# A change to a kernel

A Trainium2 kernel in raw Bass. Each change is traced through the code before it is run; then its result is given, and at the end why.

## The inputs

The reference program's inputs, by name, type and shape:

~~~text
x: float32 [32, 64, 1024]
itok_B_0_15: int32 [32]
itok_B_3_7: int32 [32]
L0_cond_weights: float32 [16, 64, 64]
L0_ffn_weight: float32 [1024, 1024]
L0_ffn_lora_A: float32 [8, 1024, 16]
L0_ffn_lora_B: float32 [8, 16, 1024]
L0_ffn_gw1: float32 [32, 1024]
L0_ffn_gb1: float32 [32]
L0_ffn_ln_gamma: float32 [32]
L0_ffn_ln_beta: float32 [32]
L0_ffn_gw2: float32 [8, 32]
L0_ffn_gb2: float32 [8]
L1_cond_weight: float32 [8, 1024, 1024]
L1_ffn_w_gate: float32 [2752, 1024]
L1_ffn_w_up: float32 [2752, 1024]
L1_ffn_w_down: float32 [1024, 2752]
~~~

## The kernel

This version passes the check below. Parts that the changes do not touch are left out, as marked.

~~~python
from contextlib import ExitStack
import concourse.bass as bass
from concourse import mybir
F32 = mybir.dt.float32
F16 = mybir.dt.float16
I8 = mybir.dt.int8
I32 = mybir.dt.int32
U8 = mybir.dt.uint8
I16 = mybir.dt.int16
ALU = mybir.AluOpType
ACT = mybir.ActivationFunctionType
X = mybir.AxisListType.X
ds = bass.ds
P = 128
NB, SEQ, D = 32, 64, 1024
NTOK = NB * SEQ
NT = NTOK // P
KC = D // P
H = D // 2
E, R, GH = 8, 16, 32
ER = E * R
CAPACITY = 3 * NTOK // E
NADP = 8
NSLOT = (NB + NADP) // 2
INNER = 2752
IC = (INNER + P - 1) // P
LAST = INNER - (IC - 1) * P
GRP = 512
HALF = GRP // 2
NP = IC // 2
NG = NTOK // GRP
TPG = GRP // P
READ_DUMMY, WRITE_DUMMY, SECOND_DUMMY = NB, NB + 2, NB + 3
ACT_COLS = (NB + 4) * SEQ
# ... lines 35 to 42 left out
QT = NT // 4
# ... lines 44 to 47 left out
NPIECE = 24
NBUF = 6
PIECE = -(-INNER * D // P * 2 // NPIECE)
F_PERM, F_COND, F_READ, F_WRITE, F_SECOND, F_RANK, F_ADP, F_CUM, F_USED, F_NEXT = 0, 32, 64, 84, 104, 124, 144, 152, 160, 161
# ... lines 52 to 54 left out
STEPS = ((1, 0, 0, True), (3, 3, 2, True), (4, 4, 1, True), (5, 5, 3, True),
         (0, 1, 0, False), (6, 2, 2, False), (2, 6, 3, False))
def build_program(nc, x, adapter_id, cond_id, cond_w, w0, lora_a, lora_b, gw1, gb1, ln_g, ln_b, gw2, gb2,
                  w1, w_gate, w_up, w_down, out):
    ctx = ExitStack()
    with ctx:
        def sb(name, shape, dt):
            return ctx.enter_context(nc.sbuf_tensor(name, shape, dt))
        def sem(name):
            return ctx.enter_context(nc.semaphore(name))
        w1s_dram = nc.dram_tensor("w1s_scratch", [NADP, KC, P, 2 * D], F16, kind="Internal").ap()
        x1_dram = nc.dram_tensor("x1_scratch", [NTOK, D], F32, kind="Internal").ap()
        wa_dram = nc.dram_tensor("wa_scratch", [NP, P, 2, 7 * H], F16, kind="Internal").ap()
        wb_dram = nc.dram_tensor("wb_scratch", [7, P, NP, H], F16, kind="Internal").ap()
        act_t = sb("act_t", [P, 2, KC, ACT_COLS], F16)
# ... lines 70 to 89 left out
        lora_a_nat = view(region_q, 56, [KC, E, R], F32)
        lora_b_nat = x1_nat[1]
        lb = view(region_q, 60, [2, D], F16)
        w0_t = view(region_w, 0, [KC, 2, KC, P], F16)
        cond_bd = view(region_w, 32, [NT, P], F32)
        tmp = view(region_w, 40, [NT, ER + GH], F32)
        ag = view(region_w, 50, [2, KC, ER + GH], F16)
        gate_prod = view(region_w, 55, [QT, E, GH], F32)
        hid2 = view(region_w, 59, [NT, GH], F32)
        tmpw = view(region_w, 64, [NT, E, R], F32)
        w1_t = region_w[:, 0:64 * 1024].bitcast(F16).rearrange("p (b s k o) -> p b s k o", b=2, s=2, k=KC)
        z_nat = [view(region_q, 58 + 4 * i, [D], F32) for i in range(2)]
        stat_in = [view(region_w, 64, [PIECE], F32), view(region_w, 72, [PIECE], F32), view(region_q, 32, [PIECE], F32),
                   view(region_q, 48, [PIECE], F32), view(region_q, 8, [PIECE], F32), view(region_q, 40, [PIECE], F32)]
        stat_gate = [view(region_w, 64 + 8 * i, [PIECE_G], F32) for i in range(2)]
        wq_gate = [view(region_q, 16, [D], F32), view(region_q, 0, [D], F32)]
        wq_up = [view(region_q, 20, [D], F32), view(region_q, 4, [D], F32)]
        wq_down = [view(region_q, 24, [D], F32), view(region_q, 44, [D], F32)]
        wd = view(region_q, 8, [8, H], F16)
        wa = [view(region_q, 28 + 8 * i, [8, H], F16) for i in range(2)]
        gate_s = [view(region_q, 48, [GRP], F32), view(region_w, 77, [GRP], F32)]
        st = [view(region_q, 50 + 8 * i, [8, HALF], F32) for i in range(2)]
        ring = [view(region_q, 14 * i, [2 * 7 * H], F16) for i in range(2)]
        ring_a = [r.rearrange("p (h o k c) -> p h o k c", h=2, o=7, k=KC // 2) for r in ring]
        ring_b = [r[:, 0:NP * H].rearrange("p (t d) -> p t d", t=NP) for r in ring]
        p1_s, u2_s, c22_s, c12_s, c21_s = [view(region_q, 28 + 2 * i, [GRP], F32) for i in range(5)]
        dp1, du2, du5 = [[view(region_q, 28 + 2 * (3 * i + j), [H], F32) for i in range(2)] for j in range(3)]
        t32 = view(region_q, 40, [4, HALF], F32)
        z32 = view(region_q, 44, [2, GRP], F32)
# ... lines 119 to 132 left out
        stat = sb("stat", [P, NPIECE], F32)
        tick = sb("tick", [1, NPIECE // 2], F32)
# ... lines 135 to 153 left out
        hid = view(region_w, 74.0, [NT, GH], F32)
        row = view(region_w, 76.0, [8, NT], F32)
        gts = view(region_w, 77.0, [6, NT, E], F32)
        cnt = sb("cnt", [P, 2, E], F32)
        okay = sb("okay", [P, 2, E], F32)
        pair = [ctx.enter_context(nc.psum_tensor(f"pair{i}", [P, D], F32)) for i in range(4)]
        def q_bank(ic, kind):
            return bank16((6, 7, 6 if isinstance(ic, int) and ic < 2 else 4)[kind])
        ix_ps = pair[0]
        def bank16(i):
            return pair[i // 2][:, (i % 2) * H:(i % 2 + 1) * H].bitcast(F16)
# ... lines 165 to 198 left out
        counted = sem("counted")
        tmpw_transposed = sem("tmpw_transposed")
        tmpw_high = sem("tmpw_high")
        tmpw_low = sem("tmpw_low")
        acc_released = sem("acc_released")
        main_done = sem("main_done")
        x1_transposed = sem("x1_transposed")
        x1_high = sem("x1_high")
        x1_low = sem("x1_low")
        x1_stored = [sem(f"x1_stored{i}") for i in range(2)]
# ... lines 209 to 214 stand in the diff
        stat_step = sem("stat_step")
        mean_done = sem("mean_done")
        scales_ready = sem("scales_ready")
        z_done = sem("z_done")
        z_copied_a = sem("z_copied_a")
        z_copied_v = sem("z_copied_v")
        z_transposed = sem("z_transposed")
        z_high = sem("z_high")
        z_low = sem("z_low")
        wq_loaded = [sem(f"wq_loaded{i}") for i in range(6)]
# ... lines 225 to 227 left out
        zeroed = sem("zeroed")
        q_turned = [sem(f"q_turned{i}") for i in range(3)]
        q_out = [sem(f"q_out{i}") for i in range(3)]
# ... lines 231 to 236 left out
        gu_done = sem("gu_done")
        gate_scaled = sem("gate_scaled")
        prod_done = sem("prod_done")
# ... lines 240 to 274 left out
        def wait_if(eng, sem, n):
            if not isinstance(n, int) or n > 0:
                eng.wait_ge(sem, n)
# ... lines 278 to 282 left out
        def chunked(a):
            return a.rearrange("p (k c) -> p k c", k=KC)
        def field(eng, at, i, hi, least=0):
            return eng.value_load(ixi[0:1, ds(at + i, 1)], min_val=least, max_val=hi)
        wd_view = w_down.rearrange("(t p) i -> p t i", p=P)
        def load_q(eng, p, h, n, last=False):
            rows, cols = ((IC - 1) * P, LAST) if last else ((p + h * NP) * P, P)
            for kind, src in enumerate((w_gate, w_up)):
                if not isinstance(p, int) or n >= 2:
                    eng.wait_ge(q_turned[kind], n - 1)
                eng.dma_start((wq_gate, wq_up)[kind][h][0:cols, :], src[ds(rows, cols), :])\
                   .then_inc(wq_loaded[2 * kind + h], 16)
            if not isinstance(p, int) or n >= 2:
                eng.wait_ge(q_turned[2], n - 1)
            eng.dma_start(wq_down[h].rearrange("p (t i) -> p t i", t=KC)[:, :, 0:cols],
                          wd_view[:, :, ds((p + h * NP - 1) * P + P, cols)]).then_inc(wq_loaded[4 + h], 16)
        def store_wa(eng, p, h, n):
            eng.wait_ge(wa_ready, n + 1)
            eng.dma_start(wa_dram[ds(p, 1), :, h].rearrange("a p n -> (a p) n"),
                          wa[h][:, 1:8, :].rearrange("p a b -> p (a b)")).then_inc(wa_stored[h], 16)
# ... lines 303 to 306 left out
        def bank(s, i):
            return pair[2 * s + i // 2][:, (i % 2) * H:(i % 2 + 1) * H]
        NPREP0 = KC
# ... lines 310 to 312 left out
        def piece_size(p):
            last = NPIECE // 2 - 1
            return PIECE if p % (last + 1) < last else INNER * D // P - last * PIECE
# ... lines 316 to 321 left out
        def _(sp):
# ... lines 323 to 328 left out
            def load_pair(dst, done, t):
                b0 = field(sp, F_PERM, 2 * t, NB - 1)
                b1 = field(sp, F_PERM, 2 * t + 1, NB - 1)
                sp.dma_start(dst[0:SEQ, :], x_rows[ds(b0 * SEQ, SEQ), :]).then_inc(done, 16)
                sp.dma_start(dst[SEQ:P, :], x_rows[ds(b1 * SEQ, SEQ), :]).then_inc(done, 16)
# ... lines 334 to 337 left out
            def load_gate(p, s, dst):
                wait_if(sp, gate_summed, p - 1)
                sp.dma_start(dst[s], gate_flat[:, ds(p * PIECE_G, PIECE_G)]).then_inc(gate_loaded[s], 16)
# ... lines 341 to 346 left out
            for k in range(KC):
# ... lines 348 to 359 left out
            for t in range(4, NT):
# ... lines 361 to 365 left out
            for t in range(2):
                sp.wait_ge(y_done, NT)
                load_pair(x_nat[t], x_loaded[t], t)
            for o in range(4, KC):
# ... lines 370 to 377 left out
            def layer0(i):
                for s in range(2):
                    t = 2 * i + s
                    sp.wait_ge(acc_released, t - 1)
# ... lines 382 to 388 left out
                    with sp.If(used > i):
# ... lines 390 to 394 left out
            for i in range(6, NT // 2):
                layer0(i)
            for p in GATE_PIECES[NT - 1]:
                load_gate(p, p % 2, stat_gate)
            sp.wait_ge(main_done, NT)
            used = field(sp, F_USED, 0, NADP)
            for r in range(1, NADP):
                before = field(sp, F_CUM, r - 2, NSLOT, least=1) if r >= 2 else None
                with sp.If(used > r):
# ... lines 404 to 420 left out
            load_q(sp, NP - 1, 0, IC - 2)
            store_wa(sp, NP - 2, 0, IC - 4)
            load_q(sp, NP - 1, 1, IC - 1, last=True)
            store_wb(sp, NP - 2)
            store_wa(sp, NP - 2, 1, IC - 3)
            store_wb(sp, NP - 1)
            def load_products(q, o):
                wait_if(sp, step_done, q - 1)
                sp.dma_start(ring_b[(q + 1) % 2], wb_dram[o]).then_inc(step_loaded[(q + 1) % 2], 16)
# ... lines 430 to 447 left out
            sp.wait_ge(wb_stored, 16 * NP)
            for kind in range(3):
                sp.wait_ge(q_turned[kind], IC)
            for s in range(2):
                sp.wait_ge(x1_stored[s], 16 * NT // 2)
            for g in range(NG):
                q0 = 18 * g
                if g == 0:
                    load_products(0, STEPS[0][1])
                load_products(q0 + 1, STEPS[1][1])
# ... lines 458 to 465 stand in the diff
                        for h in range(2):
                            sp.wait_ge(wa_stored[h], 16 * NP)
                    load_unit(q0 + 7, 0, 0)
                for tp in range(2):
                    store_out(g, tp, out12_done, 2 * g + tp + 1)
                if g < NG - 1:
                    load_unit(q0 + 8, 1, 1)
                for tp in range(2):
                    store_out(g, tp + 2, out21_done, 2 * g + tp + 1)
                if g < NG - 1:
                    with sp.Fori(1, NP // 2) as i:
                        for s in range(2):
                            load_unit(q0 + 7 + 2 * i + s, 2 * i + s, s)
                    load_unit(q0 + 7 + NP - 1, NP - 1, 0)
                    load_products(q0 + 18, STEPS[0][1])
# ... lines 481 to 483 left out
        def _(pool):
# ... lines 485 to 509 left out
            pool.memset(act_t[:, :, :, NTOK:ACT_COLS], 0.0).then_inc(consts_ready, 1)
            flat = [w.rearrange("a b -> (a b)").rearrange("(p n) -> p n", p=P) for w in (w_up, w_down)]
            def load_piece(p):
                n, at_p = piece_size(p), p % (NPIECE // 2) * PIECE
                wait_if(pool, stat_done, p - NBUF + 1)
                pool.dma_start(stat_in[p % NBUF][:, 0:n], flat[p // (NPIECE // 2)][:, at_p:at_p + n])\
                    .then_inc(stat_loaded[p % NBUF], 16)
            pool.wait_ge(stat_summed, 1)
            for k in range(NPIECE // 2):
                ahead = field(pool, F_NEXT, k, NADP - 1)
                pool.wait_ge(w1_loaded, ahead * 16 + 16)
                pool.tensor_tensor(tick[:, k:k + 1], ones[0:1, 0:1], ones[0:1, 0:1], ALU.mult)
                if k > 0:
                    pool.wait_ge(z_done, k)
                if k == 1:
                    pool.wait_ge(x1_transposed, NT)
                    pool.wait_ge(acc_released, NT)
                    for s in range(2):
# ... lines 528 to 533 stand in the diff
                    .then_inc(inter_low, 1)
            for g in range(1, NG):
                with pool.Fori(0, NP // 2) as i:
                    for s in range(2):
                        low_inter(g, 2 * i + s, s)
                low_inter(g, NP - 1, 0)
        @block.tensor
        def _(pe):
            def transpose8(dst, src, idn):
                for k in range(KC):
                    mm = pe.transpose(dst[:, k * P:(k + 1) * P], src[:, k * P:(k + 1) * P], idn[:, :])
                return mm
            def prep(r, slot, loads, p, free):
                pe.wait_ge(w_loaded[slot], loads)
                wait_if(pe, w_low, free)
                transpose8(pair[p], w_nat[slot], ident).then_inc(w_transposed, 1)
            def ix_sum(dst, lhs, rhs):
                return pe.matmul(dst, lhs, rhs, start=True, stop=True)
# ... lines 552 to 580 left out
            for k in range(KC):
                mm = pe.transpose(pair[2][:, k * GH:(k + 1) * GH], gw1_nat[0:GH, k * P:(k + 1) * P],
                                  ident[0:GH, 0:GH])
            mm.then_inc(gw1_transposed, 1)
            for r in range(2, 4):
                prep_w0(r)
            def mix(t, slot, s, loads):
# ... lines 588 to 590 left out
                for k in range(KC):
                    mm = pe.matmul(pair[s][:, k * P:(k + 1) * P], mix_nat[slot][:, k * P:(k + 1) * P],
                                   at(cond_bd, t), start=True, stop=True)
                mm.then_inc(y_done, 1)
            def gate(t, s):
                pe.wait_ge(y_low, t + 1)
                wait_if(pe, tmp_copied, t - 1)
                dst = pair[2][:, s * H:s * H + ER + GH]
                n = 0
                for k in range(KC):
                    for a, b in ((0, 0), (0, 1), (1, 0)):
                        mm = pe.matmul(dst, act_t[:, a, k, ds(t * P, P)], ag[:, b, k, :],
                                       start=(n == 0), stop=(n == 3 * KC - 1))
                        n += 1
                mm.then_inc(tmp_done, 1)
# ... lines 606 to 624 left out
            gate(NT - 1, 1)
            def main(t, s, q):
                if q == 0 and s < 3:
                    wait_if(pe, acc_released, t - 1)
                for k in (2 * q, 2 * q + 1):
                    for a, b in ((0, 0), (0, 1), (1, 0)):
                        for h in range(2):
                            pe.matmul(pair[s][:, h * H:(h + 1) * H], act_t[:, a, k, ds(t * P, P)],
                                      w0_t[:, 4 * h:4 * h + 4, b, k, :],
                                      start=(k == 0 and a + b == 0), stop=False)
            def lora(t, s):
                for a, b in ((0, 0), (0, 1), (1, 0)):
                    for h in range(2):
                        mm = pe.matmul(pair[s][:, h * H:(h + 1) * H], tmpw_t[:, a, ds(t * P, P)],
                                       lb[:, b, h * H:(h + 1) * H], start=False, stop=(a == 1))
                mm.then_inc(main_done, 1)
            def turn_x1(t, s):
                pe.wait_ge(acc_released, t + 1)
                wait_if(pe, x1_low, t)
                transpose8(pair[2], x1_nat[s], ident).then_inc(x1_transposed, 1)
            pe.wait_ge(y_low, NT)
# ... lines 646 to 650 left out
            pe.wait_ge(tmp_copied, NT)
            pe.matmul(pair[2][:, 0:2 * E], ones[:, :], cnt[:, :, :].rearrange("p a b -> p (a b)"),
                      start=True, stop=True).then_inc(counted, 1)
            def turn_tmpw(half):
                for t in range(8 * half, 8 * half + 8):
                    mm = pe.transpose(pair[2][:, (t % 8) * P:(t % 8 + 1) * P],
                                      tmpw[:, t, :, :].rearrange("p a b -> p (a b)"), ident[:, :])
                mm.then_inc(tmpw_transposed, 1)
# ... lines 659 to 681 left out
                    main(t, s, 0)
                    turn_x1(t - 1, 1 - s)
                    for q in range(1, 4):
                        main(t, s, q)
                    lora(t, s)
            with loop(pe, 2, NT // 2) as i:
                layer0(i)
            def slot_fields(k):
                return field(pe, F_RANK, k, NADP - 1), field(pe, F_READ, k, NB * SEQ)
            def linear(k, s, fields=None):
# ... lines 692 to 698 stand in the diff
                buf = (rank + 1) % 2
                n = 0
                for c in range(KC):
                    for a, b in ((0, 0), (0, 1), (1, 0)):
                        for h in range(2):
                            mm = pe.matmul(pair[s][:, h * H:(h + 1) * H], act_t[:, a, c, ds(at, P)],
                                           w1_t[:, ds(buf, 1), b, c, h * H:(h + 1) * H].rearrange("p x o -> p (x o)"),
                                           start=(n == 0), stop=(n == 3 * KC - 1))
                        n += 1
                mm.then_inc(z_done, 1)
            def linear_t(k, s):
                pe.wait_ge(z_copied_a, k + 1)
                pe.wait_ge(z_copied_v, k + 1)
                pe.wait_ge(x1_low, NT) if isinstance(k, int) and k == 0 else wait_if(pe, z_low, k)
                transpose8(pair[2], z_nat[s], ident).then_inc(z_transposed, 1)
            pe.wait_ge(consts_ready, 9)
            def layer1(i):
                linear(2 * i + 1, 1)
                linear_t(2 * i, 0)
                linear(2 * i + 2, 0)
                linear_t(2 * i + 1, 1)
            linear(0, 0)
            turn_x1(NT - 1, 1)
            linear(1, 1)
            linear_t(0, 0)
            pe.wait_ge(x1_low, NT)
            linear(2, 0)
            linear_t(1, 1)
            with loop(pe, 1, NSLOT // 2 - 4) as i:
                layer1(i)
            def halves(a):
                return a.bitcast(F16).rearrange("p (k c two) -> p k c two", k=KC, two=2)[:, :, :, 0]
            def turn_q(n, h, p, kinds=(2, 0, 1)):
                for kind in kinds:
                    pe.wait_ge(*((rounded[kind], n + 1) if kind else ((rounded[0], rounded_odd)[h], p + 1)))
                    if isinstance(n, int) and n < 2 and kind == 2:
                        pe.wait_ge(q_out[0], n + 1)
                    elif isinstance(n, int) and 0 < n <= 2 and kind == 0:
                        pe.wait_ge(q_out[2], n)
                    elif not isinstance(n, int) or n > 0:
                        pe.wait_ge(q_out[kind], n)
                    src = halves((wq_gate[h], wq_up[h], wq_down[h])[kind])
                    dst = q_bank(n, kind)
# ... lines 742 to 747 stand in the diff
                linear_t(k - 1, 1 - s)
                with pe.If(pairs > k):
                    if k < NSLOT - 1:
                        optional(k + 1, 1 - s, pairs)
                    else:
                        linear_t(k, s)
            k = FIRST_OPTIONAL
# ... lines 755 to 763 stand in the diff
            fields = slot_fields(k - 1)
            turn_q(0, 0, 0, (0, 1))
            linear_t(k - 3, 0)
            turn_q(0, 0, 0, (2,))
            linear(k - 1, 0, fields)
# ... lines 769 to 787 stand in the diff
                else:
                    at_g, quarter = g - 1, o - 3
                c = at_g * GRP + quarter % 2 * HALF
                return [act_t[:, a, quarter // 2 * 4 + k, c:c + HALF] for a in range(2)]
            def unit(g, i, s):
                base = NP * (g - 1) + 2 * i + s
                s_bank = (s + g) % 2
                pe.wait_ge(step_loaded[s], 16 * i + 16 * (9 * g - 5 + s))
                if isinstance(i, int) and i == 0:
                    pe.wait_ge(t_low, 4 * g)
# ... lines 798 to 800 left out
                for j in range(7):
# ... lines 802 to 808 left out
                    for h in (1, 0):
                        for k in range(KC // 2):
                            moving = token_op(g, o_b, k)
                            for a in range(2):
                                mm = pe.matmul(bank(s_bank, b)[:, (1 - h) * HALF:(2 - h) * HALF],
                                               ring_a[s][:, h, o_a, k], moving[a],
                                               start=(opens and h == 1 and k == 0 and a == 0),
                                               stop=((not opens or b == 1) and h == 0 and k == KC // 2 - 1
                                                     and a == 1),
                                               skip_group_check=True)
                    mm.then_inc(gs_done if j < 6 else step_done, 1)
            def down(g):
                for j in range(7):
                    o_a, o_b, b, opens = STEPS[j]
# ... lines 823 to 825 left out
                    for part in ((range(0, NP - 1), range(NP - 1, NP)) if j == 0 else (range(NP),)):
                        for tp in range(2):
                            s_bank = (NP + g + tp) % 2
                            if j == 0 and part[0] == 0 and tp == 0:
                                pe.wait_ge(inter_low, NP * g + NP - 1)
                                if g == 0:
                                    for kind in range(3):
                                        pe.wait_ge(q_out[kind], IC)
                            if j == 0 and part[0] == 0 and tp == 1:
                                if g == 0:
                                    pe.wait_ge(prod_done, IC)
# ... lines 837 to 841 left out
                                pe.wait_ge(dp1_copied, 2 * g + tp + 1)
                            if j == 5:
                                pe.wait_ge(du5_done, 2 * g + tp + 1)
                            if j == 6:
                                pe.wait_ge(out22_done, 2 * g + tp + 1)
                            for p in part:
                                for a in range(2):
                                    mm = pe.matmul(bank(s_bank, b), iop[:, a, p, o_a, tp * P:(tp + 1) * P],
                                                   ring_b[r][:, p], start=(opens and p == 0 and a == 0),
                                                   stop=(not opens or b == 1) and p == NP - 1 and a == 1,
# ... lines 852 to 858 stand in the diff
            with loop(pe, 1, NP - 1) as i:
                turn_q(2 * i + 1, 1, i)
                gate_up(2 * i, 0)
                turn_q(2 * i + 2, 0, i + 1)
                gate_up(2 * i + 1, 1)
            turn_q(IC - 1, 1, NP - 1)
            gate_up(IC - 2, 0)
            gate_up(IC - 1, 1)
            down(0)
            for g in range(1, NG):
# ... lines 869 to 876 left out
        def _(act):
            def high(dst, src, scale):
                return act.activation(dst, src, ACT.Copy, scale=scale)
            ps8 = [p[:, :].rearrange("p (k c) -> p k c", k=KC) for p in pair]
# ... lines 881 to 886 left out
            high(ag[:, 0, :, ER:ER + GH], pair[2][:, 0:KC * GH].rearrange("p (k c) -> p k c", k=KC),
# ... lines 888 to 890 left out
            def y_part(t, s):
                act.wait_ge(y_done, t + 1)
                high(act_t[:, 0, :, ds(t * P, P)], ps8[s], ACT_SCALE).then_inc(y_high, 1)
            def tmp_part(t, s):
                act.wait_ge(tmp_done, t + 1)
                high(at(tmp, t),
                     pair[2][:, s * H:s * H + ER + GH], 1.0 / PROD).then_inc(tmp_copied, 1)
# ... lines 898 to 910 left out
            act.wait_ge(lora_loaded, 16 * KC)
# ... lines 912 to 915 left out
            for dst, src in ((g1b[:, :], gb1), (lng[:, :], ln_g), (lnb[:, :], ln_b),
                             (g2w, gw2.rearrange("e h -> (e h)")), (g2b[:, :], gb2)):
                act.dma_start(dst, src.partition_broadcast(P)).then_inc(small_loaded, 16)
# ... lines 919 to 934 left out
            tmp_part(NT - 1, 1)
# ... lines 936 to 951 left out
            for i in range(2):
                act.wait_ge(tmpw_transposed, i + 1)
                high(tmpw_t[:, 0, i * D:(i + 1) * D], pair[2][:, :], 1.0).then_inc(tmpw_high, 1)
                store_w(6 + i, 2 + i)
            def x1_part(t, s):
                act.wait_ge(x1_transposed, t + 1)
                high(act_t[:, 0, :, ds(t * P, P)], ps8[2], ACT_SCALE).then_inc(x1_high, 1)
                act.dma_start(x1_dram[ds(t * P, P), :], x1_nat[s]).then_inc(x1_stored[s], 16)
            def prep_part(i, t):
                used = field(act, F_USED, 0, NADP)
                with act.If(used > i):
# ... lines 963 to 969 left out
            with act.Fori(1, NT // 2) as i:
# ... lines 971 to 973 left out
            def copy_z(k, s):
                act.wait_ge(z_done, k + 1)
                high(z_nat[s][:, 0:H], pair[s][:, 0:H], 1.0 / PROD).then_inc(z_copied_a, 1)
            def high_z(k):
# ... lines 978 to 980 left out
                high(act_t[:, 0, :, ds(d0, SEQ)], ps8[2][:, :, 0:SEQ], ACT_SCALE)
                high(act_t[:, 0, :, ds(d1, SEQ)], ps8[2][:, :, SEQ:P], ACT_SCALE).then_inc(z_high, 1)
# ... lines 983 to 988 left out
            with act.Fori(0, NPIECE // 4) as i:
# ... lines 990 to 993 left out
            for r in range(1, NADP):
                with act.If(used > r):
                    for s in range(4):
                        act.wait_ge(w_stored[s], stores(2 * r + 2))
            for s in range(2):
                act.wait_ge(x1_stored[s], 16 * NT // 2)
            load_q(act, 0, 0, 0)
            def round_q(n, h, p):
                for kind in ((1, 2), (1, 2, 0))[h]:
                    act.wait_ge(clipped[kind], n + 1)
                    tile = (wq_gate[h], wq_up[h], wq_down[h])[kind]
                    act.activation(tile, tile, ACT.Copy, bias=ROUND, scale=inv[:, kind:kind + 1])\
                       .then_inc(rounded[kind] if kind else rounded_odd, 1)
            def store_q(n, h, p, kinds=(2, 0, 1)):
                for kind in kinds:
                    act.wait_ge(q_turned[kind], n + 1)
                    src = q_bank(n, kind).bitcast(I16).rearrange("p (a b) -> p a b", a=2)
                    if kind == 0 and (not isinstance(n, int) or n >= 2):
                        act.wait_ge(gu_done, n - 1)
# ... lines 1013 to 1015 left out
                    if kind < 2:
                        dst = wa[h][:, 2 - 2 * kind:4 - 2 * kind]
                    else:
                        dst = wd[:, 0:8:7] if h == 0 else wd[:, 1:3]
                    act.activation(dst, src, ACT.Copy, bias=-BITS).then_inc(q_out[kind], 1)
            def evacuate(m, c, p):
                if c % 2 == 1:
                    store_q(m + 1, 0, p + 1, (0, 1))
                    if not isinstance(m, int) or 1 < m < IC - 2:
                        round_q(m + 2, 1, p + 1)
                    store_q(m + 1, 0, p + 1, (2,))
                else:
                    if not isinstance(m, int) or m < IC - 1:
                        store_q(m + 1, 1, p)
                    if not isinstance(m, int) or m < IC - 2:
                        round_q(m + 2, 0, p + 1)
            def scale_gate(n, s):
                act.wait_ge(gu_done, n + 1)
                wait_if(act, prod_done, n - 1)
                act.activation(gate_s[s], pair[0][:, s * H:(s + 1) * H], ACT.Copy, scale=inter_c[:, 0:1])                   .then_inc(gate_scaled, 1)
# ... lines 1036 to 1055 left out
            def high_t(g, k):
                act.wait_ge(t_ready, 4 * g + k + 1)
                act.activation(act_t[:, 0, k::4, g * GRP:(g + 1) * GRP],
                               t32[:, :, :].rearrange("p (q a) c -> p q (a c)", q=2), ACT.Copy).then_inc(t_high, 1)
            def optional(k, s, pairs):
                with act.If(pairs > k):
                    copy_z(k, s)
                high_z(k - 1)
                with act.If(pairs > k):
                    if k < NSLOT - 1:
                        optional(k + 1, 1 - s, pairs)
                    else:
                        high_z(k)
# ... lines 1069 to 1074 stand in the diff
            act.wait_ge(scales_ready, 1)
            load_q(act, 0, 1, 1)
            pairs = field(act, F_CUM, NADP - 1, NSLOT)
            round_q(0, 0, 0)
            high_z(k - 4)
            copy_z(k - 2, 1)
            store_q(0, 0, 0, (0, 1))
            high_z(k - 3)
            store_q(0, 0, 0, (2,))
            round_q(1, 1, 0)
# ... lines 1085 to 1089 left out
            optional(k, 1, pairs)
# ... lines 1091 to 1103 left out
            for m in range(17, IC + 1):
                scale_gate(m - 1, (m - 1) % 2)
                if m < IC - 1:
# ... lines 1107 to 1109 left out
            for g in range(NG):
# ... lines 1111 to 1121 left out
                if g < NG - 1:
                    for k in range(1, KC // 2):
                        high_t(g, k)
        @block.vector
        def _(v):
            ps8 = [p[:, :].rearrange("p (k c) -> p k c", k=KC) for p in pair]
            def low(dst, src, scale, hi):
                return v.scalar_tensor_tensor(out=dst, in0=src, scalar=scale, in1=hi,
# ... lines 1130 to 1135 left out
            def compare(dst, row, column, op, scale=None):
                if scale is None:
                    return v.tensor_scalar(dst, row, column, None, op)
                return v.tensor_scalar(dst, row, column, scale, op, ALU.mult)
# ... lines 1140 to 1200 left out
            low(ag[:, 1, :, ER:ER + GH], pair[2][:, 0:KC * GH].rearrange("p (k c) -> p k c", k=KC),
# ... lines 1202 to 1204 left out
            def low_y(t, s):
                v.wait_ge(y_high, t + 1)
                low(act_t[:, 1, :, ds(t * P, P)], ps8[s], ACT_SCALE, act_t[:, 0, :, ds(t * P, P)])\
# ... lines 1208 to 1223 left out
            def per_channel(a, n=NT):
                return a.unsqueeze(1).broadcast_to([P, n, a.shape[1]])
            def per_token(a, n):
                return a.unsqueeze(2).broadcast_to([P, NT, n])
# ... lines 1228 to 1263 left out
            for i in range(1, 4):
                first = 2 if i == 1 else 1
                for c in range(4):
# ... lines 1267 to 1269 left out
                    if c == first:
                        gate_moments(i - 1)
                    if c == first + 1:
# ... lines 1273 to 1299 left out
            gthen(v.tensor_scalar(okay[:, :, :], pair[2][:, 0:2 * E].rearrange("p (a b) -> p a b", a=2),
# ... lines 1301 to 1306 left out
            for e in range(E):
                ins = v.tensor_tensor(tmpw[:, :, e, :], tmp[:, :, e * R:(e + 1) * R],
                                      wgt[:, :, e].unsqueeze(2).broadcast_to([P, NT, R]), ALU.mult)
            ins.then_inc(tmpw_ready, 1)
            for o in range(4, KC):
                low_w(o, o - 4)
            for i in range(2):
                v.wait_ge(tmpw_high, i + 1)
                low(tmpw_t[:, 1, i * D:(i + 1) * D], pair[2][:, :], 1.0, tmpw_t[:, 0, i * D:(i + 1) * D])\
                    .then_inc(tmpw_low, 1)
            def residual(t, s, acc):
# ... lines 1318 to 1320 left out
                v.scalar_tensor_tensor(out=x1_nat[s], in0=acc[:, :], scalar=1.0 / PROD, in1=x_nat[s],
                                       op0=ALU.mult, op1=ALU.add).then_inc(acc_released, 1)
            def low_x1(t):
                v.wait_ge(x1_high, t + 1)
                low(act_t[:, 1, :, ds(t * P, P)], ps8[2], ACT_SCALE, act_t[:, 0, :, ds(t * P, P)])\
                    .then_inc(x1_low, 1)
            def prep_low(i, t):
                used = field(v, F_USED, 0, NADP)
                with v.If(used > i):
                    for q in range(4):
                        low_w(4 * t + q, q)
            residual(0, 0, pair[0])
            residual(1, 1, pair[1])
            low_x1(0)
            residual(2, 0, pair[3])
# ... lines 1336 to 1338 left out
            residual(3, 1, pair[1])
            prep_low(1, 3)
            low_x1(3)
            with v.Fori(2, 5) as i:
                for s in range(2):
                    residual(2 * i + s, s, pair[s])
                    prep_low(i, 2 * i + s)
                    low_x1(2 * i + s)
            for t in range(10, NT):
                residual(t, t % 2, pair[t % 2])
# ... lines 1349 to 1356 left out
            def copy_z(k, s):
                v.wait_ge(z_done, k + 1)
                v.tensor_scalar(z_nat[s][:, H:D], pair[s][:, H:D], 1.0 / PROD, None, ALU.mult).then_inc(z_copied_v, 1)
            def low_z(k, last=False):
# ... lines 1361 to 1363 left out
                low(act_t[:, 1, :, ds(d0, SEQ)], ps8[2][:, :, 0:SEQ], ACT_SCALE, act_t[:, 0, :, ds(d0, SEQ)])
                low(act_t[:, 1, :, ds(d1, SEQ)], ps8[2][:, :, SEQ:P], ACT_SCALE, act_t[:, 0, :, ds(d1, SEQ)])\
                    .then_inc(z_low, 1)
            def sum_piece(p):
                v.wait_ge(stat_loaded[p % NBUF], 16 * (p // NBUF) + 16)
                v.tensor_reduce(stat[:, p:p + 1], stat_in[p % NBUF][:, 0:piece_size(p)], X, ALU.add,
                                apply_absolute_value=True).then_inc(stat_done, 1)
            copy_z(0, 0)
            for j in range(NPIECE // 2):
# ... lines 1373 to 1377 left out
            def optional(k, s, pairs):
                with v.If(pairs > k):
                    copy_z(k, s)
                low_z(k - 1)
                with v.If(pairs > k):
                    if k < NSLOT - 1:
                        optional(k + 1, 1 - s, pairs)
                    else:
                        low_z(k)
                with v.If(pairs <= k):
                    v.tensor_copy(cnt[0:1, 0, 0:1], out_c[0:1, :]).then_inc(z_low, NSLOT - k)
            def quantize(n, h, p, last=False):
# ... lines 1390 to 1398 stand in the diff
                if h == 0:
                    v.wait_ge(clipped[0], n + 1)
                    v.tensor_scalar(wq_gate[h], wq_gate[h], inv[:, 0:1], ROUND, ALU.mult, ALU.add)\
                     .then_inc(rounded[0], 1)
            def turn_b(p):
                v.wait_ge(q_out[2], 2 * p + 2)
                v.tensor_tensor(wd[:, 3], wd[:, 7], wd[:, 0], ALU.subtract).then_inc(wb_step, 1)
                v.tensor_tensor(wd[:, 5], wd[:, 2], wd[:, 7], ALU.subtract).then_inc(wb_step, 1)
                v.wait_ge(wb_step, 3 * p + 2)
                v.tensor_tensor(wd[:, 4], wd[:, 5], wd[:, 0], ALU.add).then_inc(wb_step, 1)
                v.wait_ge(wb_step, 3 * p + 3)
                v.tensor_tensor(wd[:, 6], wd[:, 1], wd[:, 4], ALU.subtract).then_inc(wb_ready, 1)
# ... lines 1411 to 1413 left out
            def turn_a(n, h):
                t = wa[h]
                v.wait_ge(q_out[0], n + 1)
                v.wait_ge(q_out[1], n + 1)
                v.tensor_tensor(t[:, 4], t[:, 0], t[:, 1], ALU.add).then_inc(wa_step, 1)
                v.tensor_tensor(t[:, 6], t[:, 2], t[:, 0], ALU.subtract).then_inc(wa_step, 1)
                v.wait_ge(wa_step, 3 * n + 2)
                v.tensor_tensor(t[:, 5], t[:, 4], t[:, 2], ALU.subtract).then_inc(wa_step, 1)
                v.wait_ge(wa_step, 3 * n + 3)
                v.tensor_tensor(t[:, 7], t[:, 3], t[:, 5], ALU.subtract).then_inc(wa_ready, 1)
# ... lines 1424 to 1431 left out
            def product(n, h, p, s):
# ... lines 1433 to 1435 left out
                dst = st[s][:, 1:8:6] if h == 0 else st[s][:, 0:3:2]
                v.tensor_tensor(dst, pair[1][:, h * H:(h + 1) * H].rearrange("p (a b) -> p a b", a=2),
                                gate_s[h].rearrange("p (a b) -> p a b", a=2), ALU.mult).then_inc(prod_done, 1)
                if h == 1:
                    v.wait_ge(prod_done, n + 1)
# ... lines 1441 to 1475 left out
            def turn_t(g, k):
                n = 4 * g + k
                wait_if(v, t_high, n)
                cols = slice((g + 1) * GRP, (g + 2) * GRP)
                v.tensor_tensor(z32, act_t[:, 0, k::4, cols], act_t[:, 1, k::4, cols], ALU.add).then_inc(t_step, 1)
# ... lines 1481 to 1489 left out
                own = slice(g * GRP, (g + 1) * GRP)
                v.tensor_tensor(act_t[:, 1, k::4, own], t32[:, :, :].rearrange("p (q a) c -> p q (a c)", q=2),
                                act_t[:, 0, k::4, own], ALU.subtract).then_inc(t_low, 1)
            def down(g):
# ... lines 1494 to 1498 left out
                def onto(dst, src):
                    return v.scalar_tensor_tensor(out=dst, in0=src, scalar=out_c[:, 0:1], in1=dst,
                                                  op0=ALU.mult, op1=ALU.add)
                if g < NG - 1:
                    if g == 0:
                        v.wait_ge(gu_done, IC)
# ... lines 1505 to 1508 left out
                    for k in range(KC // 2):
                        turn_t(g, k)
                banks = [[bank((NP + g + tp) % 2, j) for j in range(4)] for tp in range(2)]
                for tp in range(2):
# ... lines 1513 to 1521 left out
                    onto(res[tp][:, H:D], du2[tp]).then_inc(dmix_done, 1)
                    onto(res[tp + 2][:, 0:H], du2[tp]).then_inc(dmix_done, 1)
                    v.wait_ge(du5_done, n + 1)
                    onto(res[tp + 2][:, H:D], du5[tp]).then_inc(dmix_done, 1)
                for tp in range(2):
                    wait_product(3, tp)
                    v.wait_ge(dmix_done, 6 * g + 3 * tp + 3)
                    onto(res[tp + 2][:, H:D], banks[tp][3]).then_inc(out22_done, 1)
                for tp in range(2):
                    wait_product(4, tp)
                    onto(res[tp][:, 0:H], banks[tp][0]).then_inc(out11_done, 1)
                for tp in range(2):
                    wait_product(5, tp)
                    onto(res[tp][:, H:D], banks[tp][2]).then_inc(out12_done, 1)
                for tp in range(2):
                    wait_product(6, tp)
                    onto(res[tp + 2][:, 0:H], banks[tp][3]).then_inc(out21_done, 1)
# ... lines 1539 to 1547 stand in the diff
            v.wait_ge(mean_done, 1)
            v.tensor_scalar(mean[:, 0:3], pair[3][:, 0:3], 1.0 / (INNER * D), None, ALU.mult).then_inc(stat_step, 1)
            v.wait_ge(stat_step, 1)
            v.tensor_scalar(clip[:, :], mean[:, 0:3], Q_EPS, None, ALU.add).then_inc(stat_step, 1)
            v.tensor_scalar(out_c[:, :], mean[:, 2:3], 1.0 / INTER_SCALE, None, ALU.mult).then_inc(stat_step, 1)
            v.scalar_tensor_tensor(out=inter_c[:, :], in0=mean[:, 0:1], scalar=INTER_SCALE / ACT_SCALE ** 2,
                                   in1=mean[:, 1:2], op0=ALU.mult, op1=ALU.mult).then_inc(stat_step, 1)
            v.wait_ge(stat_step, 4)
            v.tensor_scalar(nclip[:, :], clip[:, :], -1.0, None, ALU.mult).then_inc(stat_step, 1)
            v.reciprocal(inv[:, :], clip[:, :]).then_inc(stat_step, 1)
            v.wait_ge(stat_step, 6)
            v.tensor_copy(mean[:, 3:4], mean[:, 2:3]).then_inc(scales_ready, 1)
            quantize(0, 0, 0)
            low_z(k - 4)
            pairs = field(v, F_CUM, NADP - 1, NSLOT)
            quantize(1, 1, 0)
            copy_z(k - 2, 1)
            low_z(k - 3)
            turn_a(0, 0)
# ... lines 1567 to 1582 stand in the diff
            with v.Fori(1, 4) as i:
# ... lines 1584 to 1601 stand in the diff
                    turn_a(m + 1, (m + 1) % 2)
            low_inter(NP - 1, (NP - 1) % 2)
            down(0)
            for g in range(1, NG):
                unit(g, 0, 0)
                unit(g, 0, 1)
                with v.Fori(1, NP // 2) as i:
                    unit(g, i, 0)
                    unit(g, i, 1)
                unit(g, NP // 2, 0)
# ... lines 1612 to 1630 left out
~~~

## The check

Each version is built for the chip and then run in the instruction-level simulator with its race detector on. The run must end, and the outputs must be finite and agree with the reference within bounds. A version can fail by a data race, a semaphore race, a deadlock, NaN or inf, wrong values, a read of memory that it has not written, or a refusal by the build. The simulator fills memory that was never written with NaN and refuses most reads of bytes that still belong to an earlier tile.

## Change 1, to the kernel above

~~~diff
--- before.py
+++ after.py
@@ -209,6 +209,7 @@
         w1_loaded = sem("w1_loaded")
         stat_loaded = [sem(f"stat_loaded{i}") for i in range(NBUF)]
         stat_done = sem("stat_done")
+        stat_done_a = sem("stat_done_a")
         gate_loaded = [sem(f"gate_loaded{i}") for i in range(2)]
         gate_summed = sem("gate_summed")
         stat_summed = sem("stat_summed")
@@ -458,8 +459,9 @@
                 if g == 0:
                     for h in range(2):
                         store_wa(sp, NP - 1, h, IC - 2 + h)
+                load_products(q0 + 2, STEPS[2][1])
                 load_res(g)
-                for j in range(2, 7):
+                for j in range(3, 7):
                     load_products(q0 + j, STEPS[j][1])
                 if g < NG - 1:
                     if g == 0:
@@ -528,6 +530,11 @@
                         pool.wait_ge(x1_stored[s], 16 * NT // 2)
                 for p in (2 * k, 2 * k + 1):
                     load_piece(p)
+            for kind in range(3):
+                tile = (wq_gate[1], wq_up[1], wq_down[1])[kind]
+                pool.wait_ge(q_turned[kind], IC - 2)
+                wait_if(pool, zeroed, kind)
+                pool.memset(chunked(tile)[:, :, LAST:P] if kind == 2 else tile[LAST:P, :], 0.0).then_inc(zeroed, 1)
             def low_inter(g, u, s):
                 pool.wait_ge(inter_high, g * NP + u + 1)
                 pool.tensor_tensor(at(iop[:, 1], u), st[s][:, 0:7], at(iop[:, 0], u), ALU.subtract)\
@@ -692,7 +699,7 @@
                 rank, at = fields or slot_fields(k)
                 if isinstance(k, int) and k == 0:
                     pe.wait_ge(x1_low, 2)
-                    pe.wait_ge(acc_released, NT)
+                    pe.wait_ge(acc_released, NT - 1)
                 pe.wait_ge(w1_loaded, rank * 16 + 16)
                 wait_if(pe, z_copied_a, k - 1)
                 wait_if(pe, z_copied_v, k - 1)
@@ -742,6 +749,20 @@
                     for k in range(KC):
                         mm = pe.transpose(dst[:, k * P:(k + 1) * P], src[:, k], ident16[:, :])
                     mm.then_inc(q_turned[kind], 1)
+            def gate_part(n, s, dst, first):
+                pe.wait_ge(q_out[0], n + 1)
+                pe.wait_ge(q_out[1], n + 1)
+                wait_if(pe, prod_done, n - 1)
+                for k in range(KC):
+                    for a in range(2):
+                        mm = pe.matmul(dst[:, s * H:(s + 1) * H],
+                                       wa[s][:, first + k // 4, (k % 4) * P:(k % 4 + 1) * P],
+                                       act_t[:, a, k, 0:GRP],
+                                       start=(k == 0 and a == 0), stop=(k == KC - 1 and a == 1))
+                return mm
+            def gate_up(n, s):
+                gate_part(n, s, pair[0], 2)
+                gate_part(n, s, pair[1], 0).then_inc(gu_done, 1)
             def optional(k, s, pairs):
                 with pe.If(pairs > k):
                     linear(k, s)
@@ -755,9 +776,9 @@
             linear(k - 4, 1)
             linear_t(k - 5, 0)
             linear(k - 3, 0)
+            fields = slot_fields(k - 2)
             pe.wait_ge(stat_summed, 2)
             pe.matmul(pair[3][:, 0:3], ones[:, :], ssum[:, 0:3], start=True, stop=True).then_inc(mean_done, 1)
-            fields = slot_fields(k - 2)
             linear_t(k - 4, 1)
             linear(k - 2, 1, fields)
             pairs = field(pe, F_CUM, NADP - 1, NSLOT)
@@ -769,19 +790,17 @@
             turn_q(1, 1, 0, (0, 1))
             linear_t(k - 2, 1)
             turn_q(1, 1, 0, (2,))
-            optional(k, 1, pairs)
-            def gate_up(n, s):
-                pe.wait_ge(q_out[0], n + 1)
-                pe.wait_ge(q_out[1], n + 1)
-                wait_if(pe, prod_done, n - 1)
-                for dst, first in ((pair[0], 2), (pair[1], 0)):
-                    for k in range(KC):
-                        for a in range(2):
-                            mm = pe.matmul(dst[:, s * H:(s + 1) * H],
-                                           wa[s][:, first + k // 4, (k % 4) * P:(k % 4 + 1) * P],
-                                           act_t[:, a, k, 0:GRP],
-                                           start=(k == 0 and a == 0), stop=(k == KC - 1 and a == 1))
-                mm.then_inc(gu_done, 1)
+            with pe.If(pairs > k):
+                linear(k, 1)
+                linear_t(k - 1, 0)
+                optional(k + 1, 0, pairs)
+                gate_up(0, 0)
+            with pe.If(pairs <= k):
+                pe.wait_ge(z_copied_a, k)
+                pe.wait_ge(z_copied_v, k)
+                gate_part(0, 0, pair[0], 2)
+                linear_t(k - 1, 0)
+                gate_part(0, 0, pair[1], 0).then_inc(gu_done, 1)
             def token_op(g, o, k):
                 if o < 3:
                     at_g, quarter = g, (0, 2, 3)[o]
@@ -852,7 +871,6 @@
                                                    skip_group_check=True)
                             if part[-1] == NP - 1:
                                 mm.then_inc(dn_done if tp == 0 else step_done, 1)
-            gate_up(0, 0)
             pe.wait_ge(z_low, NSLOT)
             turn_q(2, 0, 1)
             gate_up(1, 1)
@@ -1069,6 +1087,10 @@
             k = FIRST_OPTIONAL
             copy_z(k - 4, 1)
             high_z(k - 5)
+            for p in (NPIECE - 2, NPIECE - 1):
+                tile = stat_in[p % NBUF][:, 0:piece_size(p)]
+                act.wait_ge(stat_loaded[p % NBUF], 16 * (p // NBUF) + 16)
+                act.activation(tile, tile, ACT.Abs, accum_out=stat[:, p:p + 1]).then_inc(stat_done_a, 1)
             copy_z(k - 3, 0)
             for s in range(2):
                 act.wait_ge(x1_stored[s], 16 * NT // 2)
@@ -1390,9 +1412,6 @@
                 for kind in range(3):
                     tile = (wq_gate[h], wq_up[h], wq_down[h])[kind]
                     if last:
-                        v.wait_ge(q_turned[kind], n - 1)
-                        rest = chunked(tile)[:, :, LAST:P] if kind == 2 else tile[LAST:P, :]
-                        v.memset(rest, 0.0).then_inc(zeroed, 1)
                         v.wait_ge(zeroed, kind + 1)
                     v.wait_ge(wq_loaded[2 * kind + h], 16 * p + 16)
                     v.tensor_scalar(tile, tile, clip[:, kind:kind + 1], nclip[:, kind:kind + 1], ALU.min, ALU.max)                     .then_inc(clipped[kind], 1)
@@ -1539,9 +1558,10 @@
             k = FIRST_OPTIONAL
             copy_z(k - 4, 1)
             low_z(k - 5)
-            for p in range(NPIECE - 4, NPIECE):
+            for p in range(NPIECE - 4, NPIECE - 2):
                 sum_piece(p)
-            v.wait_ge(stat_done, NPIECE)
+            v.wait_ge(stat_done, NPIECE - 2)
+            v.wait_ge(stat_done_a, 2)
             v.tensor_reduce(ssum[:, 1:3], stat[:, :].rearrange("p (a b) -> p a b", a=2), X, ALU.add)\
                 .then_inc(stat_summed, 1)
             copy_z(k - 3, 0)
@@ -1567,16 +1587,16 @@
             quantize(2, 0, 1)
             copy_z(k - 1, 0)
             low_z(k - 2)
+            turn_b(0)
+            turn_a(1, 1)
             optional(k, 1, pairs)
             quantize(3, 1, 1)
-            turn_b(0)
-            turn_a(1, 1)
             for m in range(1, 4):
                 product(m - 1, (m - 1) % 2, (m - 1) // 2, (m - 1) // 2 % 2)
+                if m > 1:
+                    quantize(m + 2, m % 2, m // 2 + 1)
                 if m == 3:
                     low_inter(0, 0)
-                if m > 1:
-                    quantize(m + 2, m % 2, m // 2 + 1)
                 if m % 2 == 0:
                     turn_b(m // 2)
                 turn_a(m + 1, (m + 1) % 2)
@@ -1584,18 +1604,18 @@
                 for c in range(4):
                     m = 4 * i + c
                     product(m - 1, (c - 1) % 2, 2 * i + (c - 1) // 2, (c - 1) // 2 % 2)
+                    quantize(m + 2, c % 2, 2 * i + c // 2 + 1)
                     if c % 2 == 1:
                         low_inter(2 * i + (c - 3) // 2, (c - 3) // 2 % 2)
-                    quantize(m + 2, c % 2, 2 * i + c // 2 + 1)
                     if c % 2 == 0:
                         turn_b(2 * i + c // 2)
                     turn_a(m + 1, (c + 1) % 2)
             for m in range(16, IC + 1):
                 product(m - 1, (m - 1) % 2, (m - 1) // 2, (m - 1) // 2 % 2)
+                if m < IC - 2:
+                    quantize(m + 2, m % 2, m // 2 + 1, last=(m == IC - 3))
                 if m % 2 == 1:
                     low_inter((m - 3) // 2, (m - 3) // 2 % 2)
-                if m < IC - 2:
-                    quantize(m + 2, m % 2, m // 2 + 1, last=(m == IC - 3))
                 if m < IC and m % 2 == 0:
                     turn_b(m // 2)
                 if m < IC - 1:
~~~

### Trace

1. The diff, in order.
- New semaphore `stat_done_a`.
- SP: `load_products(q0 + 2, ...)` moves ahead of `load_res(g)`; the loop starts at 3.
- Pool: three memsets of `wq_*[1]` tails, incrementing `zeroed`; they leave vector's `quantize(last)`.
- PE: `linear(0,0)` waits `acc_released` NT-1, not NT.
- PE: `gate_up` is split into `gate_part`. `optional(k,1)` plus the later `gate_up(0,0)` become two branches on `pairs`. `slot_fields(k-2)` moves up.
- ACT: pieces 22 and 23 are summed with `ACT.Abs`, in place, into `stat[:, 22:24]`.
- Vector: sums only 20 and 21; `turn_b(0)` and `turn_a(1,1)` go before `optional`; `quantize` and `low_inter` swap.

2. Constants: IC = 22, NP = 11, LAST = 64, NT = 16, NSLOT = 20. PIECE = ceil(22016*2/24) = 1835 fp32, 7340 bytes.

3. SP reorder. Could the early load wait on something that needs `load_res`? For g=0, `load_products(2)` waits `step_done` 1, the end of PE step j=0. Step 0 shows waits on `inter_low`, `q_out` and `prod_done`, none of which comes from the residual. Its ring is (2+1)%2 = 1, last read by step 0, which `step_done` 1 covers. For g=1, q=20 again uses ring 1 and waits 19. The body of `load_res` is left out, but the early load needs nothing it delivers.

4. Pool memsets. The old vector wait was `q_turned[kind]` >= n-1 = 20; Pool waits IC-2 = 20. The tile with h=1 was last read by `turn_q(19)`, which makes the count 20. The concurrent last DMA fills rows 0:64 (or chunk columns 0:64) while the memset fills 64:128, so they are disjoint. `wait_if(pool, zeroed, kind)` gives 0, 1, 2. Vector keeps `v.wait_ge(zeroed, kind + 1)` and the `wq_loaded` wait of 16*10+16 = 176. The removed vector wait is carried transitively by `zeroed`. Pool reaches `q_turned` 20 before its g >= 1 `low_inter` work, and PE does not need that work before `turn_q(19)`. These are SBUF fp32 operands, legal on Pool.

5. `acc_released` 15. Releases count residuals, so 15 means `residual(14, 0, pair[0])` is done. `linear(0,0)` writes `pair[0]` only; residual 15 reads `pair[1]`. Before `linear(1,1)` touches `pair[1]`, `turn_x1(NT-1,1)` waits `acc_released` 16. W1 has its own `w1_loaded` wait.
Does anything use `z_done` 1 to mean residual 15 finished? Pool at k=1 waits `x1_transposed` NT and `acc_released` NT explicitly. ACT `copy_z(0,0)` writes `z_nat[0]`, bytes 58-60 K of `region_q`; vector writes 60-62 K, where `lb` lies. `lb` is read by `lora(15)`, earlier on PE than `z_done`; matmuls complete in order. The placement of `x_nat` and `x1_nat` is left out. Since `lb` occupies 60-64 K through all of layer 0, and Pool guards the lower pieces with `acc_released` NT, no overlap shows.

6. ACT pieces. Slots are 22%6 = 4 (`region_q` 8 K) and 23%6 = 5 (40 K). The wait is 16*3+16 = 64 on each, four loads per slot. `load_piece(22)` waits `stat_done` 17 and `load_piece(23)` waits 18; vector still reaches 22. Can Pool be stuck? At k=11 it needs `z_done` 11, while ACT is already past `copy_z(k-4)`. FIRST_OPTIONAL's definition is left out; the printed PE loop ends with `linear(12)`, so FIRST_OPTIONAL is 17 and that copy is slot 13.

7. Among the later writers of these bytes, `wq_down[1]` at 44 K and `wa[1]` at 36-44 K overlap slot 5, and `wd` at 8 K overlaps slot 4. `load_q(act, 0, 1, 1)` follows `scales_ready`, which follows `mean_done`, `stat_summed` 2 and vector's `stat_done_a` 2. So the in-place write is finished. `load_q(act,0,0,0)` touches 16-28 K only. Vector's reduce waits both `stat_done` 22 and `stat_done_a` 2. Abs with fp32 accumulation yields the same absolute sum up to rounding; the Trainium skill's ScalarE page lists abs as a filler function of every set, and its ScalarE activation tables page states that the accumulator adds fp32 results.

8. PE branch pairs > 17: `linear(17,1)`, `linear_t(16,0)`, `optional(18,0)`, `gate_up(0,0)`. That is the old `optional(17,1)` unfolded, followed by the same gate. With pairs 18, the trailing `linear_t(17,1)` waits both copies at 18 before the gate overwrites `pair[0]` and `pair[1]`.

9. PE branch pairs <= 17. The waits `z_copied_a` and `z_copied_v` >= 17 cover the reads of `pair[0]` by slot 16. `gate_part` waits `q_out[0]` and `q_out[1]` >= 1, then writes bank 0. `linear_t(16)` writes banks 4 and 5; the second part writes bank 2, released by copy 15. Each group is closed within its part. `gu_done` on the last matmul covers the first part too, by in-order completion.

10. Does the early gate read unfinished `act_t[..., 0:512]`? That is blocks 0 to 7. PE has passed `linear_t(15)`, which waited `z_low` 15. With each slot holding at least one block in sorted order, blocks 0-7 belong to slots at most 7. Slots 15 and 16 have at least 30-8 = 22 blocks before them. Slot field construction is left out; under the shown sorted READ/WRITE scheme nothing overlaps.

11. Vector's early `turn_b(0)` waits `q_out[2]` >= 2. If ACT stored slice 1 after its `optional`, pairs > 17 would form a cycle: `high_z(17)` needs PE `linear_t(17)`, which needs vector `copy_z(17)`. Is the store earlier? PE's `turn_q(1,1,0,(2,))` waits `q_out[0]` 2 before its own optional work, so the kind-0 store must precede it. The kind-2 store sits in unseen ACT lines 1085-1089, whose five lines fit `copy_z(k-1)`, two stores, `high_z(k-2)` and a round, as for slice 0. No printed line supports the cycle. The turns touch `wd` and `wa[1]`, with step counts 3p and 3n unchanged.

12. Swap in the loops. `quantize(m+2)` needs loads gated by `turn_q(m)`, which PE issues before `gate_up(m-1)`, already consumed by `product(m-1)`. At m=2, n=4 waits `q_turned` 3; at m=19, n=21 needs 20 and `store_wa(18)`, ready at m=17. None needs `low_inter` of the same trip. `product` still stands in the same order to `low_inter`, so `st` reuse is unchanged.

13. Weighing: no printed line gives a fault. The riskiest new access is `gate_part(0, 0, pair[0], 2)` before `linear_t(16)`, closed by `pe.wait_ge(z_copied_a, k)` and its vector twin. The residual risk is the unseen ACT order around slice 1, or an unseen wait on `stat_done` of 24. The forecast is a pass.

Verdict before the run: it passes the check (chance of passing: 82 in 100).

### Result

The version passed the check. It also gave the right result on a Trainium2 chip.

## Why change 1 passed

A near version failed with a data race:

~~~text
RaceCondition: Serialization hazard (Pool instruction with Q7 core 0 writing SBUF partitions 64-79 then Pool instruction with Q7 core 4 writing SBUF partitions 64-79): the earlier instruction is Pool instruction #84 and engine Pool is only synchronized with Pool instructions through #46 when the current instruction issues; two Q7 cores both reading, or both writing, the same 16 SBUF partitions at the same time can corrupt data and hang the Pool engine (seen on trn2 hardware). Make the Pool engine wait for the earlier instruction's completion before it issues the current one.
Earlier instruction:
[cut]
~~~

From that version to this one:

~~~diff
--- before.py
+++ after.py
@@ -534,4 +534,5 @@
                 tile = (wq_gate[1], wq_up[1], wq_down[1])[kind]
                 pool.wait_ge(q_turned[kind], IC - 2)
+                wait_if(pool, zeroed, kind)
                 pool.memset(chunked(tile)[:, :, LAST:P] if kind == 2 else tile[LAST:P, :], 0.0).then_inc(zeroed, 1)
             def low_inter(g, u, s):
~~~

The new Pool block most easily breaks against itself. For kinds 0 and 1 it clears `tile[LAST:P, :]`. LAST is 64, so the operand starts at partition 64 and Q7 core 0 writes partitions 64-79. For kind 2 it clears `chunked(tile)[:, :, LAST:P]` on all 128 partitions from start 0, so core 4 writes 64-79. The tiles differ, but the 16 SBUF partitions are the same, and consecutive Pool instructions do not hold one core back for another.

The near version lacked only `wait_if(pool, zeroed, kind)`. Its message gives core 0, then core 4, both writing 64-79. The later instruction is therefore the kind 2 memset, and the earlier, #84, is likely the kind 1 memset; the message does not print the pair. The remaining `pool.wait_ge(q_turned[kind], IC - 2)` follows PE progress and says nothing about the preceding memset. With the line, kind 2 waits for `zeroed` 2, both earlier memsets' completions.

The deciding rule is the message's: no two Q7 cores may write the same 16 partitions at once. The GPSIMD page of the Trainium skill adds that consecutive Pool instructions are not a barrier between the Q7 cores. Before the change the clears were `v.memset`, so no Q7 core wrote them. This version passed in the simulator and on the chip.

The trace in hindsight. The forecast was right. Step 4 came closest: it read `wait_if(pool, zeroed, kind)` as 0, 1, 2 and found the memset and the last DMA disjoint. It never compared start partition 64 with start 0, so the Q7 hazard that this wait closes went unexamined, and step 13 named another access as riskiest.

Step 11 rested on the left-out ACT lines and a guess at their order; step 5 rested partly on unseen placements, step 6 on the unseen FIRST_OPTIONAL and step 10 on unseen slot fields. The pass settles for the inputs run that step 11's feared cycle does not occur and that no unseen wait needs `stat_done` 24. A branch on `pairs` that those inputs did not take was not run.

To carry over. When memsets move from the Vector engine to Pool, compare the start partitions of consecutive Pool operands: if different Q7 cores reach the same 16 partitions, even in different tiles, check for a wait on the earlier instruction's completion.
